# A change to a kernel

A Trainium2 kernel in raw Bass. Each change is traced through the code before it is run; then its result is given, and at the end why.

## The inputs

From the reference program:

~~~python
kernel_name = 'mk_sandwich_d2_jaxref_r8_62d920'
~~~

The reference program's inputs, by name, type and shape:

~~~text
L0_attn_x: float32 [2, 1024, 512]
L0_attn_w1: float32 [512, 512]
L0_attn_w2: float32 [512, 512]
L0_attn_b2: float32 [512]
L0_attn_sparse_mask: float32 [512, 512]
L0_ffn_gate_q: int32 [1376, 512]
L0_ffn_gate_scale: float32 [1376]
L0_ffn_gate_A: float32 [512, 32]
L0_ffn_gate_B: float32 [32, 1376]
L0_ffn_up_q: int32 [1376, 512]
L0_ffn_up_scale: float32 [1376]
L0_ffn_up_A: float32 [512, 32]
L0_ffn_up_B: float32 [32, 1376]
L0_ffn_down_q: int32 [512, 1376]
L0_ffn_down_scale: float32 [512]
L0_ffn_down_A: float32 [1376, 32]
L0_ffn_down_B: float32 [32, 512]
L1_attn_wq: float32 [512, 512]
L1_attn_wk: float32 [128, 512]
L1_attn_wv: float32 [128, 512]
L1_attn_wo: float32 [512, 512]
L1_ffn_A: float32 [8, 16, 512]
L1_ffn_B: float32 [8, 512, 16]
L1_ffn_Wr: float32 [8, 512]
L1_ffn_br: float32 [8]
~~~

## The kernel

This version passes the check below. Parts that the changes do not touch are left out, as marked.

~~~python
from contextlib import ExitStack
import numpy as np
import concourse.bass as bass
from concourse import mybir
F32 = mybir.dt.float32
BF16 = mybir.dt.bfloat16
F16 = mybir.dt.float16
I32 = mybir.dt.int32
ALU = mybir.AluOpType
ACT = mybir.ActivationFunctionType
AXX = mybir.AxisListType.X
ds = bass.ds
P = 128
BATCH, SEQ, D = 2, 1024, 512
TILES = BATCH * SEQ // P
SEQ_TILES = SEQ // P
DC = D // P
INNER = 1376
IT = (INNER + P - 1) // P
I_LAST = INNER - (IT - 1) * P
RANK = 32
Q_ZERO, Q_STEP, LR_SCALE = 7.5, 0.005, 0.02
HEADS, KV, HD = 32, 8, 16
GQ = HEADS // KV
CHUNK = 16
# ... lines 26 to 43 stand in the diff
SLOT = IT * D
UPQ_AT, DOWNQ_AT, GATEQ_AT = REG, REG + SLOT, REG + 2 * SLOT
WD_AT, HT_AT, WQKV_AT = DOWNQ_AT, UPQ_AT, GATEQ_AT
WU_AT = GATEQ_AT + 3 * DC * D
WG_AT = WU_AT + DC * INNER // 2
ATTN0_AT = WG_AT + DC * INNER // 2
GATE_LOW_AT = ATTN0_AT + DC * D
UP_LOW_AT = GATE_LOW_AT + INNER // 2
# ... lines 52 to 59 left out
ARENA = 53100
class Count:
    def __init__(self, sem):
        self.sem, self.total, self.base, self.n = sem, 0, 0, 0
    def enter(self, i, per):
        self.base, self.n, self.per = i * per + self.total, 0, per
    def leave(self, turns):
        assert self.n == self.per, (self.n, self.per)
        self.total += turns * self.per
        self.base, self.n = self.total, 0
    def settle(self):
        self.total, self.base, self.n = self.base + self.n, self.base + self.n, 0
    def mark(self, ins):
        ins.then_inc(self.sem, 1)
        self.n += 1
    def wait(self, eng):
        eng.wait_ge(self.sem, self.base + self.n)
    def wait_apart(self, eng, turnstile):
        self.wait(eng)
        eng.sem_inc(turnstile, 1)
class Mem:
    def __init__(self, nc, ctx):
        self.nc, self.ctx = nc, ctx
        self.arena = ctx.enter_context(nc.sbuf_tensor("arena", [P, ARENA], F32))
        self.banks = [ctx.enter_context(nc.psum_tensor(f"bank{i}", [P, 512], F32)) for i in range(8)]
        self.turnstile, self.last_in = self.sem("turnstile"), self.sem("last_in")
        c = CONST_AT
        self.ident = self.f32(c, P); c += P
        self.causal = self.bf16(c, P); c += P // 2
# ... lines 89 to 94 stand in the diff
        self.sin = self.f32(c, SEQ_TILES * HD); c += SEQ_TILES * HD
        self.eps = self.f32(c, TILES); c += TILES
        self.half = self.f32(c, TILES); c += TILES
# ... lines 98 to 106 left out
        self.rs = [self.f32(c + i, 1) for i in range(2)]; c += 2
        self.ms = [self.f32(c + i, 1) for i in range(2)]; c += 2
# ... lines 109 to 115 stand in the diff
        return self.arena[:, at:at + (n + 1) // 2].bitcast(BF16)[:, 0:n]
    def f16(self, at, n):
        return self.arena[:, at:at + (n + 1) // 2].bitcast(F16)[:, 0:n]
# ... lines 119 to 124 left out
        def take(n, dtype=F32):
            words = n if dtype == F32 else (n + 1) // 2
            view = {F32: self.f32, BF16: self.bf16, F16: self.f16}[dtype](place[0], n)
            place[0] += words
            assert place[0] <= limit, place[0]
            return view
# ... lines 131 to 133 left out
def rstd_all(pool, m, seq, a=0, b=TILES):
    mv = m.mv_next.rearrange("p (t s) -> p t s", s=2)[:, a:b]
    rstd, shift, scaled_mean = m.rstd[:, a:b], m.shift[:, a:b], m.ve16[:, a:b]
    seq.mark(pool.tensor_tensor(out=rstd, in0=mv[:, :, 1], in1=m.eps[:, a:b], op=ALU.add))
    seq.wait(pool)
    seq.mark(pool.tensor_tensor(out=shift, in0=rstd, in1=m.half[:, a:b], op=ALU.pow))
    seq.wait(pool)
    seq.mark(pool.tensor_copy(rstd, shift))
    seq.wait(pool)
    seq.mark(pool.tensor_tensor(out=scaled_mean, in0=mv[:, :, 0], in1=rstd, op=ALU.mult))
    seq.wait(pool)
    return pool.tensor_tensor(out=shift, in0=m.zero16[:, a:b], in1=scaled_mean, op=ALU.subtract)
def branch_stats(dve, m, seq, p, y):
    seq.mark(dve.bn_stats(out=m.stats[p], in_=y))
    seq.wait_apart(dve, m.turnstile)
    return dve.bn_aggr(out=m.mv[p], in_=m.stats[p])
def branch_rstd(pool, m, seq, p):
    seq.mark(pool.tensor_tensor(out=m.ve[p], in0=m.mv[p][:, 1:2], in1=m.eps[:, 0:1], op=ALU.add))
    seq.wait(pool)
    return pool.tensor_tensor(out=m.rs[p], in0=m.ve[p], in1=m.half[:, 0:1], op=ALU.pow)
def branch_add(dve, m, seq, p, y, tile, last=False):
    x = m.x(tile)
    seq.mark(dve.scalar_tensor_tensor(out=m.ms[p], in0=m.mv[p][:, 0:1], scalar=-1.0, in1=m.rs[p],
                                      op0=ALU.mult, op1=ALU.mult))
    seq.mark(dve.scalar_tensor_tensor(out=x, in0=y, scalar=m.rs[p], in1=x, op0=ALU.mult, op1=ALU.add))
    seq.wait(dve)
    if last:
        return dve.tensor_scalar(out=x, in0=x, scalar1=m.ms[p], scalar2=None, op0=ALU.add)
    seq.mark(dve.tensor_scalar(out=x, in0=x, scalar1=m.ms[p], scalar2=None, op0=ALU.add))
    seq.wait_apart(dve, m.turnstile)
    seq.mark(dve.bn_stats(out=m.stats_x[p], in_=x))
    seq.wait_apart(dve, m.turnstile)
    seq.mark(dve.bn_aggr(out=m.mv_x[p], in_=m.stats_x[p]))
    seq.wait(dve)
# ... lines 168 to 174 left out
def load_gated_weights(sp, m, dram, GB, UB, down_scale):
# ... lines 176 to 182 left out
    sp.dma_start(down_scale, dram["down_scale"].unsqueeze(0).to_broadcast([P, D])).then_inc(m.low_in, 16)
def setup_and_sparse(nc, m, s, dram):
# ... lines 185 to 187 left out
    take = m.taker(WORK, DAT_AT)
    xn, xT, y = [take(D) for _ in range(2)], [take(D) for _ in range(2)], [take(D) for _ in range(Y)]
    cst, st16 = take(6 * P), take(6 * TILES)
# ... lines 191 to 209 left out
    dve_seq, pool_seq = Count(s("a_dve_seq")), Count(s("a_pool_seq"))
    with nc.Block() as block:
        @block.sync
        def _(sp):
            for c in range(DC):
                sp.dma_start(W1[:, c * D:(c + 1) * D], dram["w1"][c * P:(c + 1) * P, :]).then_inc(w_in[c], 16)
                sp.dma_start(W2T[:, c * D:(c + 1) * D], dram["w2T"][c * P:(c + 1) * P, :]).then_inc(w_in[c], 16)
                if c == 0:
                    sp.dma_start(cst, dram["consts"][:, 0:6 * P]).then_inc(consts_in, 16)
# ... lines 219 to 222 left out
            for row in (0, 32, 64):
                sp.dma_start(b2[row:row + 1, :], dram["b2"].rearrange("(a d) -> a d", a=1)).then_inc(b2_in, 16)
# ... lines 225 to 233 left out
        def _(pool):
# ... lines 235 to 238 left out
            pool.memset(ones, 1.0).then_inc(consts_ready, 1)
            pool.wait_ge(consts_in, 16)
# ... lines 241 to 246 stand in the diff
            pool.tensor_copy(m.own_chunk, cst[:, 2 * P:3 * P])
            pool.tensor_copy(m.cos, cst[:, 3 * P:4 * P])
            pool.tensor_copy(m.sin, cst[:, 4 * P:5 * P])
            pool.tensor_copy(m.chunk_before, cst[:, 5 * P:5 * P + CPT])
            pool.tensor_copy(m.chunk_own, cst[:, 5 * P + CPT:5 * P + 2 * CPT])
            for first, end in ((0, 4), (4, TILES)):
                pool.wait_ge(x_stats, end)
                rstd_all(pool, m, pool_seq, first, end).then_inc(rstd_ready, 1)
            two = slice(RANK, 2 * RANK)
            def alone(ins):
                pool_seq.mark(ins)
                pool_seq.wait(pool)
# ... lines 259 to 266 left out
            for u in range(TILES // 2):
                for p in range(2):
                    pool.wait_ge(stats_ready, u * 2 + p + 1)
                    branch_rstd(pool, m, pool_seq, p).then_inc(branch_rstd_ready, 1)
# ... lines 271 to 351 left out
        def _(dve):
# ... lines 353 to 368 left out
            two, three = slice(32, 64), slice(64, 65)
# ... lines 370 to 402 left out
def gated(nc, m, s, dram):
    G = 4
    W = [m.f16(at, DC * INNER) for at in (WG_AT, WU_AT)]
    low = [low_factor(m, at) for at in (GATE_LOW_AT, UP_LOW_AT)]
    both_A = m.f32(BOTH_A_AT, DC * 2 * RANK)
    take = m.taker(WORK, DAT_AT)
    xT, high, rest = take(DC * G * P), take(DC * G * P, F16), take(DC * G * P, F16)
# ... lines 410 to 421 left out
    dve_seq, pool_seq = Count(s("b_dve_seq")), Count(s("b_pool_seq"))
# ... lines 423 to 426 left out
    def rows(i):
# ... lines 428 to 434 left out
    with nc.Block() as block:
# ... lines 436 to 559 left out
        def _(dve):
# ... lines 561 to 579 left out
            def part_h(g, i):
                r = rows(i)
                high, rest = halves_of(HT_AT, i)
                dve.wait_ge(h_high_ready, g * IT + (i + 2))
                dve.tensor_tensor(out=rest[0:r, :], in0=h[i % 2][0:r, :], in1=high[0:r, :], op=ALU.subtract).then_inc(h_rest_ready, 1)
            def group(g, last_group):
                for i in range(IT):
                    r = rows(i)
                    for k, out in enumerate((gate[i % 2], up)):
# ... lines 589 to 593 left out
                        dve.scalar_tensor_tensor(out=out[0:r, :], in0=m.banks[k][0:r, :], scalar=m.scales[0:r, k * IT + i:k * IT + i + 1],
                                                 in1=low_sum[k][0:r, :], op0=ALU.mult, op1=ALU.add).then_inc(combined, 1)
# ... lines 596 to 598 left out
                    dve.tensor_tensor(out=h[i % 2][0:r, :], in0=up[0:r, :],
                                      in1=silu[i % 2][0:r, :], op=ALU.mult).then_inc(h_ready, 1)
# ... lines 601 to 625 left out
            def part_down(i):
                r = rows(i)
                high, rest = halves_of(WD_AT, i)
                dve.wait_ge(wd_high_ready, i + 1)
                dve.tensor_tensor(out=rest[0:r, :], in0=wd[i % 2][0:r, :], in1=high[0:r, :], op=ALU.subtract).then_inc(wd_ready, 1)
# ... lines 631 to 640 left out
        def _(pool):
            rstd_all(pool, m, pool_seq).then_inc(rstd_ready, 1)
            pool_seq.settle()
            def group(g, _):
                pool_seq.enter(g, G)
                for t in range(G):
                    pool.wait_ge(stats_ready, g * G + (t + 1))
                    branch_rstd(pool, m, pool_seq, t % 2).then_inc(branch_rstd_ready, 1)
            over_groups(pool, group)
def project(nc, m, s, dram):
    W = m.f32(WQKV_AT, DC * QKV)
    take = m.taker(WORK, ARENA - SEQ)
# ... lines 653 to 660 stand in the diff
    products, raw_ready, v_ready, spun_ready = s("c_products"), s("c_raw"), s("c_v"), s("c_spun")
    rotated_ready, high_ready, high_rows_ready = s("c_rotated"), s("c_high"), s("c_high_rows")
    rows_ready, rows_out = s("c_rows_ready"), [s(f"c_rows_out{b}") for b in range(2)]
    v_blank, rows_in = s("c_v_blank"), s("c_rows_in")
    dve_seq, pool_seq = Count(s("c_dve_seq")), Count(s("c_pool_seq"))
# ... lines 666 to 672 stand in the diff
        return heads(ap[:, HEADS * HD:QK]).unsqueeze(2).to_broadcast([P, KV, n, HD])
# ... lines 674 to 680 stand in the diff
                    to = dram["rows"][b * KV:(b + 1) * KV].rearrange("k p (t w) -> p k t w", t=SEQ_TILES)[:, :, ds(i, 1), :].squeeze(2)
                    sp.wait_ge(high_rows_ready, k + 1)
                    sp.wait_ge(rows_ready, k + 1)
                    sp.dma_start(to[:, :, 0:GQ * ROWS], q_rows[b].rearrange("p (k w) -> p k w", k=KV)).then_inc(rows_out[b], 16)
                    sp.dma_start(to[:, :, GQ * ROWS:], k_rows[b].rearrange("p (k w) -> p k w", k=KV)).then_inc(rows_out[b], 16)
# ... lines 686 to 715 left out
        def _(act):
# ... lines 717 to 719 left out
            def keep(k, b):
                act.wait_ge(turned, k + 1)
                act.activation(xT[b], m.banks[b][:, :], ACT.Copy).then_inc(xT_ready, 1)
            def evacuate(i, b):
# ... lines 724 to 727 left out
                act.activation(raw[b][:, D:QK], m.banks[4 + b][:, 0:QK - D], ACT.Copy).then_inc(raw_ready, 1)
                v = v_all.rearrange("p (b k t c) -> p b k t c", b=BATCH, k=KV, t=SEQ_TILES)[:, b]
                act.activation(v[:, :, ds(i, 1), 0:HD].squeeze(2), heads(m.banks[4 + b][:, QK - D:QKV - D]), ACT.Copy).then_inc(v_ready, 1)
            def cut(i, b):
                k = i * 2 + b
                act.wait_ge(rotated_ready, k + 3)
# ... lines 734 to 740 stand in the diff
            for b in range(2):
                normed(0, b)
# ... lines 743 to 758 left out
        def _(pool):
            v = v_all.rearrange("p (n c) -> p n c", c=32)
            pool.memset(v[:, :, HD + 1:], 0.0)
            pool.memset(v[:, :, HD:HD + 1], 1.0).then_inc(v_blank, 1)
            rstd_all(pool, m, pool_seq).then_inc(rstd_ready, 1)
            pool.sem_inc(rotated_ready, 2)
            for b in range(2):
                pool.sem_inc(rows_out[b], 32)
            pool_seq.settle()
            with pool.Fori(0, SEQ_TILES) as i:
                for b in range(2):
# ... lines 770 to 772 left out
                    pool.sem_inc(m.turnstile, 1)
                    h = HD // 2
                    for lo, hi in ((0, h), (h, 0)):
                        last = pool.tensor_tensor(out=heads(spun[b])[:, :, lo:lo + h], in0=heads(raw[b])[:, :, hi:hi + h],
                                                  in1=sin[:, :, lo:lo + h].to_broadcast([P, QK // HD, h]), op=ALU.mult)
                    last.then_inc(spun_ready, 1)
        @block.vector
# ... lines 780 to 788 stand in the diff
                    dve.wait_ge(raw_ready, k + 1)
                    dve_seq.mark(dve.tensor_tensor(out=heads(rotated[b]), in0=heads(raw[b]),
                                                   in1=cos.to_broadcast([P, QK // HD, HD]), op=ALU.mult))
                    dve_seq.wait(dve)
                    dve.wait_ge(spun_ready, k + 1)
# ... lines 794 to 815 stand in the diff
    spare = m.taker(LWORK, WO_PARTS_AT)
    N = GQ * P
# ... lines 818 to 844 stand in the diff
    mask_ready, minus_ready = s("d_mask"), s("d_minus")
    mask_turned, mask_kept = s("d_mask_turned"), s("d_mask_kept")
# ... lines 847 to 859 stand in the diff
    class Step:
        def __init__(self, t, k):
            self.g, self.at, self.k, self.p = t * 2 + k // SEQ_TILES, k % SEQ_TILES, k, k // SEQ_TILES % 2
            self.i = ORDER[self.at]
# ... lines 864 to 870 stand in the diff
        return [st for st in steps if st.exists], Step(t, 2 * u).g, u % 4
    def is_first(g):
        return isinstance(g, int) and g == 0
    def ring_of_score(st, number):
        closes = 0 if is_first(st.g) else min((st.at + 1) // 2, CLOSES) - CLOSES
        return st.g * RING + (score_at[st.at] + number + closes)
    def ring_of_close(g, place):
        last = isinstance(g, int) and g == GROUPS
        return g * RING + ((0 if last else score_at[2 * place + 1]) + place - CLOSES)
    def bank_of_score(st, number):
        closes = 0 if is_first(st.g) else min((st.at + 1) // 2, CLOSES)
        return (score_at[st.at] + number + closes) % 3
    def closed_bank(g, place):
        return ((0 if isinstance(g, int) and g == GROUPS else score_at[2 * place + 1]) + place) % 3
    def stages(t, u):
# ... lines 886 to 892 stand in the diff
            at = min((first + BURST + 1.7) / (len(tiles) + 1.5), 0.985)
# ... lines 894 to 908 stand in the diff
        places = [(starts[max(n - ahead, 0)] / at if front else 0.99, x) for n, x in enumerate(scores)]
# ... lines 910 to 915 left out
    def over_units(eng, body, seq=None, per=0):
        for u in range(4):
            body(0, u)
        if seq:
            seq.settle()
        with eng.Fori(0, GROUPS // 2 - 1) as t:
            if seq:
                seq.enter(t, per)
            for u in range(4, SEQ_TILES + 4):
                body(t, u)
        if seq:
            seq.leave(GROUPS // 2 - 1)
        for u in range(4, SEQ_TILES + 4):
            body(GROUPS // 2 - 1, u)
    with nc.Block() as block:
        @block.sync
        def _(sp):
            def load_rows(g, p):
                sp.dma_start(staged[p], dram["rows"][ds(g, 1)].squeeze(0)).then_inc(staged_in[p], 16)
            def load_v(g, p):
                sp.dma_start(v_staged[p], m.arena[:, ds(g * (SEQ_TILES * 32) + V_AT, SEQ_TILES * 32)]).then_inc(v_in[p], 16)
            def store(g, p):
                sp.wait_ge(reduced, ring_of_close(g + 1, CLOSES - 1) + 4)
                sp.dma_start(m.arena[:, ds(g * (SEQ_TILES * GQ * HD) + O_AT, SEQ_TILES * GQ * HD)], o_staged[p]).then_inc(stored[p], 16)
# ... lines 940 to 952 left out
            for p in range(2):
                sp.wait_ge(stored[p], 16 * (GROUPS // 2 + 1))
        @block.tensor
        def _(pe):
            def turn_q(st):
# ... lines 958 to 964 stand in the diff
                    pe.wait_ge(top_kept, g * TT + half)
                if half == 0:
# ... lines 967 to 998 stand in the diff
                bank = back_bank[u % 2]
# ... lines 1000 to 1008 stand in the diff
                elif extra:
# ... lines 1010 to 1012 left out
            def weigh(tiles):
                done, at = tiles[-1][0], tiles[-1][1]
                pe.wait_ge(probs_ready, done.g * BK + (back_at[done.at] + at + 3))
# ... lines 1016 to 1025 left out
            def close(t, u):
# ... lines 1027 to 1029 left out
                pe.wait_ge(reduced, ring + 1)
                bank = score_bank[closed_bank(g, place)]
                for n, st in enumerate(steps):
                    last = pe.transpose(bank[:, n * P:(n + 1) * P], ot[st.slot], m.ident)
                last.then_inc(scored, 1)
            def body(t, u):
                for stage, st, n in schedule(t, u):
# ... lines 1037 to 1045 left out
                        masked_score(st, n)
                    elif stage == "burst":
# ... lines 1048 to 1053 stand in the diff
                turn_q(Step(0, k))
            over_units(pe, body)
        @block.scalar
        def _(act):
            act.sem_inc(probs_ready, 2)
# ... lines 1059 to 1074 stand in the diff
                act.wait_ge(summed, st.g * BK + (u + 1))
                act.activation(probs[u % PROBS], back_bank[u % 2][:, :], ACT.Exp, scale=float(HD) ** -0.5).then_inc(probs_ready, 1)
            def keep_sums(st):
                act.wait_ge(summed, st.g * BK + (back_at[st.at + 1] + PROBS))
                act.activation(ot[st.slot], sums[st.k % 2], ACT.Copy).then_inc(ot_ready, 1)
            def body(t, u):
# ... lines 1081 to 1093 left out
            for k in range(2):
                keep_q(Step(0, k))
# ... lines 1096 to 1101 stand in the diff
                steps, g, place = closing(t, u)
                n, inv = len(steps), inverse[place]
                dve.wait_ge(scored, ring_of_close(g, place) + 1)
# ... lines 1105 to 1108 left out
                dve_seq.wait(dve)
# ... lines 1110 to 1114 left out
                last.then_inc(reduced, 1)
            def choose(front):
                p, p4 = front.k % 2, front.k % 4
                i = front.i
                n = (i + 1) * CPT
# ... lines 1120 to 1175 stand in the diff
                for st in front[:1]:
                    choose(st)
                if closing(t, u)[0]:
# ... lines 1179 to 1214 stand in the diff
                    for h in range(GQ):
                        last = pool.tensor_scalar(out=chunk_diag[st.slot][:, h * P:(h + 1) * P], in0=m.ident_bf,
                                                  scalar1=own_dropped[p4][:, h:h + 1], scalar2=NEG, op0=ALU.mult, op1=ALU.mult)
                    last.then_inc(diag_ready, 1)
# ... lines 1219 to 1233 stand in the diff
    sp.dma_start(m.f32(LBT_AT, D), dram["lora_BT"]).then_inc(m.last_in, 16)
    sp.dma_start(m.f32(BR_AT, LORA_H)[0:1, :], dram["br"].rearrange("(a h) -> a h", a=1)).then_inc(m.last_in, 16)
LAST_LOADS = 4
# ... lines 1237 to 1243 left out
WO_UNIT = 64.0
def output_weights(m):
    n = DC * D
    return m.f32(WOT_AT, n), m.f16(WO_PARTS_AT, n), m.f16(WO_PARTS_AT + n // 2, n)
def output_and_routed(nc, m, s, dram):
    (_, wo_high, wo_rest), low_w = output_weights(m), m.f32(LOWW_AT, DC * LOW_N)
    LR = LORA_H * LORA_R
    take = m.taker(LWORK, WO_PARTS_AT)
    two = lambda n: [take(n) for _ in range(2)]
# ... lines 1253 to 1256 left out
    ls, lsT, e, score = two(P), two(P), two(LORA_H), two(LORA_H)
    peak, total, share = two(1), two(1), two(1)
# ... lines 1259 to 1269 left out
    dve_seq, pool_seq = Count(s("e_dve_seq")), Count(s("e_pool_seq"))
# ... lines 1271 to 1276 left out
    with nc.Block() as block:
        @block.sync
        def _(sp):
            def gather(k):
# ... lines 1281 to 1283 left out
                sp.dma_start(o_tile[k % 2].rearrange("p (k c) -> p k c", k=KV), o_all[:, b, :, t, :]).then_inc(gathered[k % 2], 16)
# ... lines 1285 to 1296 left out
        def _(pe):
# ... lines 1298 to 1322 left out
            def low(k):
# ... lines 1324 to 1326 left out
                bank = low_bank[k % 2]
# ... lines 1328 to 1395 left out
        def _(dve):
# ... lines 1397 to 1410 left out
            def shares(k):
# ... lines 1412 to 1417 left out
                dve.tensor_tensor(out=ls[p].rearrange("p (h r) -> p h r", h=LORA_H), in0=low_bank[p][:, 0:LR].rearrange("p (h r) -> p h r", h=LORA_H),
                                  in1=score[p].unsqueeze(2).to_broadcast([P, LORA_H, LORA_R]), op=ALU.mult).then_inc(ls_ready, 1)
            keep_o_rest(0)
            for k in rounds():
                if holds(k - LAG_LS):
                    n = k - LAG_LS
                    dve.wait_ge(low_made, n + 1)
                    dve.tensor_reduce(out=peak[n % 2], in_=low_bank[n % 2][:, LR:LOW_N], axis=AXX, op=ALU.max, negate=True).then_inc(peak_ready, 1)
# ... lines 1426 to 1438 left out
        def _(pool):
            def root(c, k):
# ... lines 1441 to 1443 left out
                pool_seq.wait(pool)
                pool_seq.mark(pool.tensor_tensor(out=rstd[c][p], in0=var[c][p], in1=m.half[:, 0:1], op=ALU.pow))
                pool_seq.wait(pool)
                pool_seq.mark(pool.tensor_tensor(out=mean[c][p], in0=mv[c][p][:, 0:1], in1=rstd[c][p], op=ALU.mult))
                pool_seq.wait(pool)
                pool.tensor_tensor(out=shift[c][p], in0=m.zero16[:, 0:1], in1=mean[c][p], op=ALU.subtract).then_inc(rstd_ready[c], 1)
# ... lines 1450 to 1454 left out
            pool_seq.wait(pool)
# ... lines 1456 to 1469 left out
def shape_constants():
    c = np.zeros((P, 6 * P), np.float32)
    row, col = np.arange(P)[:, None], np.arange(P)[None, :]
# ... lines 1473 to 1479 left out
    sin[:, :HD // 2] *= -1
    lay = lambda t: t.reshape(SEQ_TILES, P, HD).transpose(1, 0, 2).reshape(P, SEQ_TILES * HD)
# ... lines 1482 to 1494 stand in the diff
          "br": "L1_ffn_br"}
def rows_by_chunk(a):
# ... lines 1497 to 1510 left out
def kernel(**inputs):
# ... lines 1512 to 1514 left out
    consts, key_rows = shape_constants()
    arrays = {"consts": consts, "key_rows": key_rows}
    arrays |= {short: np.ascontiguousarray(inputs[name]) for short, name in _NAMES.items()}
    arrays["x"] = arrays["x"].reshape(BATCH * SEQ, D)
    turned = turned_weights({name: np.asarray(a) for name, a in inputs.items() if name.startswith("L")})
# ... lines 1520 to 1526 stand in the diff
    return r.results[0]["out"].reshape(BATCH, SEQ, D)
~~~

## The check

Each version is built for the chip and then run in the instruction-level simulator with its race detector on. The run must end, and the outputs must be finite and agree with the reference within bounds. A version can fail by a data race, a semaphore race, a deadlock, NaN or inf, wrong values, a read of memory that it has not written, or a refusal by the build. The simulator fills memory that was never written with NaN and refuses most reads of bytes that still belong to an earlier tile.

## Change 1, to the kernel above

~~~diff
--- before.py
+++ after.py
@@ -26,18 +26,21 @@
 CPT = P // CHUNK
 TOPK = 8
 PARTS = 3
-ROWS = 6 * HD
+TERMS = 3
+ROWS = TERMS * HD
+MASK_AT = 64
 LORA_H, LORA_R = 8, 16
 EPS = 1e-5
 NEG = -float(2.0 ** 100)
+DROP = -60000.0
 TAKEN = 3e38
 QK = (HEADS + KV) * HD
 QKV = QK + KV * HD
 GROUPS = BATCH * KV
 ST_TILE = (GQ + 1) * ROWS
 ST_W = SEQ_TILES * ST_TILE
-MASK_ROWS = 3 * CPT + PARTS
-KROWS = ROWS + MASK_ROWS
+MASK_ROWS = (SEQ_TILES - 2) * CPT + 1
+KROWS = MASK_AT + MASK_ROWS
 X_AT = 0
 CONST_AT = X_AT + TILES * D
 REG = CONST_AT + 1152
@@ -89,6 +92,7 @@
         self.own_chunk = self.bf16(c, P); c += P // 2
         self.ident_bf = self.bf16(c, P); c += P // 2
         self.ident4 = self.bf16(c, 4 * P); c += 2 * P
+        self.ident_half = self.f16(c, P); c += P // 2
         self.chunk_before = self.f32(c, CPT); c += CPT
         self.chunk_own = self.f32(c, CPT); c += CPT
         self.cos = self.f32(c, SEQ_TILES * HD); c += SEQ_TILES * HD
@@ -109,7 +113,7 @@
         self.stats_x = [self.f32(c + 6 * i, 6) for i in range(2)]; c += 12
         self.mv_x = [self.f32(c + 2 * i, 2) for i in range(2)]; c += 4
         assert c <= REG, c - CONST_AT
-        self.key_aug = [self.bf16(ARENA - (2 - i) * SEQ // 2, SEQ) for i in range(2)]
+        self.key_aug = [self.f16(ARENA - (2 - i) * SEQ // 2, SEQ) for i in range(2)]
     def f32(self, at, n):
         return self.arena[:, at:at + n]
     def bf16(self, at, n):
@@ -241,6 +245,7 @@
             pool.wait_ge(consts_ready, 1)
             pool.tensor_copy(m.ident, cst[:, 0:P]).then_inc(consts_ready, 1)
             pool.tensor_copy(m.ident_bf, cst[:, 0:P])
+            pool.tensor_copy(m.ident_half, cst[:, 0:P])
             for h in range(4):
                 pool.tensor_copy(m.ident4[:, h * P:(h + 1) * P], cst[:, 0:P])
             pool.tensor_copy(m.causal, cst[:, P:2 * P])
@@ -653,8 +658,8 @@
     xn, xT = [take(D) for _ in range(2)], [take(D) for _ in range(2)]
     raw, spun = [take(QK) for _ in range(2)], [take(QK) for _ in range(2)]
     rotated = [take(QK) for _ in range(2)]
-    part = [[take(QK, BF16) for _ in range(PARTS)] for _ in range(2)]
-    q_rows, k_rows = [take(HEADS * ROWS, BF16) for _ in range(2)], [take(KV * ROWS, BF16) for _ in range(2)]
+    part = [[take(QK, F16) for _ in range(2)] for _ in range(2)]
+    q_rows, k_rows = [take(HEADS * ROWS, F16) for _ in range(2)], [take(KV * ROWS, F16) for _ in range(2)]
     key_rows = take(SEQ)
     v_all = m.f32(V_AT, GROUPS * SEQ_TILES * 32)
     rstd_ready, xn_ready, turned, xT_ready = s("c_rstd"), s("c_xn"), s("c_turned"), s("c_xT")
@@ -666,7 +671,7 @@
     def heads(ap):
         return ap.rearrange("p (h d) -> p h d", d=HD)
     def slots(ap):
-        return ap.rearrange("p (h r d) -> p h r d", r=6, d=HD)
+        return ap.rearrange("p (h r d) -> p h r d", r=TERMS, d=HD)
     def q_of(ap, n):
         return heads(ap[:, 0:HEADS * HD]).unsqueeze(2).to_broadcast([P, HEADS, n, HD])
     def k_of(ap, n):
@@ -674,7 +679,7 @@
     with nc.Block() as block:
         @block.sync
         def _(sp):
-            sp.dma_start(key_rows[ROWS:KROWS, :], dram["key_rows"]).then_inc(rows_in, 16)
+            sp.dma_start(key_rows[MASK_AT:KROWS, :], dram["key_rows"]).then_inc(rows_in, 16)
             with sp.Fori(0, SEQ_TILES) as i:
                 for b in range(2):
                     k = i * 2 + b
@@ -734,7 +739,7 @@
                 act.activation(part[b][0], rotated[b], ACT.Copy).then_inc(high_ready, 1)
                 act.wait_ge(rows_out[b], i * 32 + 32)
                 act.wait_ge(high_ready, k + 1)
-                act.activation(slots(q_rows[b])[:, :, 0:3, :], q_of(part[b][0], 3), ACT.Copy).then_inc(high_rows_ready, 1)
+                act.activation(slots(q_rows[b])[:, :, 0:2, :], q_of(part[b][0], 2), ACT.Copy).then_inc(high_rows_ready, 1)
             act.sem_inc(v_ready, 2)
             act.wait_ge(rstd_ready, 1)
             act.wait_ge(v_blank, 1)
@@ -780,9 +785,10 @@
         def _(dve):
             dve.wait_ge(rows_in, 16)
             for k in range(2):
-                dve.tensor_copy(m.key_aug[k][ROWS:KROWS, :], key_rows[ROWS:KROWS, :])
+                dve.memset(m.key_aug[k][32:MASK_AT, :], 0.0)
+                dve.tensor_copy(m.key_aug[k][MASK_AT:KROWS, :], key_rows[MASK_AT:KROWS, :])
             with dve.Fori(0, SEQ_TILES) as i:
-                dve_seq.enter(i, 12)
+                dve_seq.enter(i, 4)
                 cos = m.cos.rearrange("p (t d) -> p t d", d=HD)[:, ds(i, 1), :]
                 for b in range(2):
                     k = i * 2 + b
@@ -794,22 +800,15 @@
                     dve.tensor_tensor(out=rotated[b], in0=rotated[b], in1=spun[b], op=ALU.add).then_inc(rotated_ready, 1)
                 for b in range(2):
                     k = i * 2 + b
-                    high, mid, low = part[b]
+                    high, low = part[b]
                     dve.wait_ge(high_ready, k + 1)
-                    dve_seq.mark(dve.tensor_tensor(out=rotated[b], in0=rotated[b], in1=high, op=ALU.subtract))
-                    dve_seq.wait(dve)
-                    dve_seq.mark(dve.tensor_copy(mid, rotated[b]))
-                    dve_seq.wait(dve)
-                    dve_seq.mark(dve.tensor_tensor(out=low, in0=rotated[b], in1=mid, op=ALU.subtract))
+                    dve_seq.mark(dve.tensor_tensor(out=low, in0=rotated[b], in1=high, op=ALU.subtract))
                     dve.wait_ge(rows_out[b], i * 32 + 32)
                     q, kk = slots(q_rows[b]), slots(k_rows[b])
-                    dve_seq.mark(dve.tensor_copy(kk[:, :, 0:4:3, :], k_of(high, 2)))
-                    dve_seq.mark(dve.tensor_copy(kk[:, :, 5:6, :], k_of(high, 1)))
-                    dve.tensor_copy(kk[:, :, 1:5:3, :], k_of(mid, 2))
-                    dve.tensor_copy(q[:, :, 3:5, :], q_of(mid, 2))
+                    dve.tensor_copy(kk[:, :, 0:3:2, :], k_of(high, 2))
                     dve_seq.wait(dve)
-                    dve.tensor_copy(kk[:, :, 2:3, :], k_of(low, 1))
-                    dve.tensor_copy(q[:, :, 5:6, :], q_of(low, 1)).then_inc(rows_ready, 1)
+                    dve.tensor_copy(kk[:, :, 1:2, :], k_of(low, 1))
+                    dve.tensor_copy(q[:, :, 2:3, :], q_of(low, 1)).then_inc(rows_ready, 1)
             dve_seq.leave(SEQ_TILES)
 def attention(nc, m, s, dram):
     take = m.taker(CWORK, WOT_AT)
@@ -818,27 +817,24 @@
     CLOSES = 3
     BURST, PROBS = 3, 9
     ORDER = [7, 0, 4, 3, 6, 1, 5, 2]
-    query_aug = [take(2 * N if i >= 4 else N, BF16) for i in ORDER]
+    query_aug = [take(N, F16) for _ in ORDER]
     chunk_diag = [take(N, BF16) for _ in ORDER]
-    staged = [take(ST_W, BF16) for _ in range(2)]
+    staged = [take(ST_W, F16) for _ in range(2)]
     v_staged = [spare(SEQ_TILES * 32) for _ in range(2)]
     probs = [take(N) for _ in range(PROBS)]
-    W = [take(GQ * 2 * (MASK_ROWS + 1), BF16) for _ in range(SEQ_TILES)]
+    W = [take(GQ * (MASK_ROWS + 1), F16) for _ in range(SEQ_TILES)]
     cmax = [take(GQ * 64) for _ in range(2)]
     left = [take(GQ * 64) for _ in range(2)]
     top = [take(GQ * TOPK) for _ in range(4)]
     own = [spare(GQ * CPT) for _ in range(4)]
     own_dropped = [take(GQ) for _ in range(4)]
-    minus = [take(GQ) for _ in range(2)]
-    minus_rest = [take(GQ) for _ in range(2)]
     ot = [spare(P) for _ in ORDER]
     inverse = [take(4 * GQ) for _ in range(CLOSES)]
     o_staged = [spare(SEQ_TILES * GQ * HD) for _ in range(2)]
-    neg_one, one_row = take(GQ), take(GQ)
+    neg_one = take(GQ)
     key_aug = m.key_aug
     score_bank, back_bank, turn_bank = m.banks[0:3], m.banks[3:5], m.banks[5]
     sums = [m.banks[6 + i][:, 0:P] for i in range(2)]
-    turn_bf = turn_bank[:, :].bitcast(BF16)
     staged_in, v_in, stored = ([s(f"d_{name}{p}") for p in range(2)] for name in ("staged", "v_in", "stored"))
     top_turned, top_kept = s("d_top_turned"), s("d_top_kept")
     scored, reduced = s("d_scored"), s("d_reduced")
@@ -847,13 +843,17 @@
     masked_scored, probs_ready, summed = s("d_masked_scored"), s("d_probs"), s("d_summed")
     ot_ready = s("d_ot")
     w_blank, top_ready, own_ready, diag_ready = s("d_w_blank"), s("d_top"), s("d_own"), s("d_diag")
-    wo_parted = s("d_wo_parted")
-    dve_seq, pool_seq = Count(s("d_dve_seq")), Count(s("d_pool_seq"))
-    halves = [1 if (i + 1) * P <= 512 else 2 for i in range(SEQ_TILES)]
-    score_at = [GQ * sum(halves[i] for i in ORDER[:n]) for n in range(SEQ_TILES + 1)]
+    query_blank = s("d_query_blank")
+    dve_seq = Count(s("d_dve_seq"))
     back_at = [sum(i + 1 for i in ORDER[:n]) for n in range(SEQ_TILES + 1)]
+    score_at = back_at
     drops_at = [sum(i >= 2 for i in ORDER[:n]) for n in range(SEQ_TILES)]
     SC, BK, TT = score_at[-1], back_at[-1], SEQ_TILES + 2
+    def pieces(i, m):
+        L = (i + 1) * P
+        return [(h, max(m * N - h * L, 0), min((m + 1) * N - h * L, L)) for h in range(GQ) if h * L < (m + 1) * N and (h + 1) * L > m * N]
+    def last_bank(i, h):
+        return ((h + 1) * (i + 1) * P - 1) // N
     RING = SC + CLOSES
     assert RING % 3 == 0 and BK % PROBS == 0 and BK % 2 == 0
     PAIR = 2 * SEQ_TILES
@@ -864,7 +864,6 @@
             self.n, self.q = t * PAIR + k, t + k // PAIR
             self.exists = not isinstance(t, int) or 0 <= t * PAIR + k < GROUPS * SEQ_TILES
             self.slot = k % SEQ_TILES
-            self.two = self.i >= 4
     def closing(t, u):
         first = {0: 4, 1: 3, 2: 3}.get(u % 4)
         steps = [Step(t, k) for k in range(2 * (u - first), 2 * (u - 2))] if first else []
@@ -886,7 +885,7 @@
         return [[st for st in (Step(t, 2 * (u - n)), Step(t, 2 * (u - n) + 1)) if st.exists] for n in (0, 1, 2, 3, -1)]
     def schedule(t, u):
         front, mid, back, end, after = stages(t, u)
-        scores = [("score", st, n) for st in front for n in range(GQ * halves[st.i])]
+        scores = [("score", st, m) for st in front for m in range(st.i + 1)]
         tiles = [(st, j) for st in back for j in range(st.i + 1)]
         backs = [(n / (len(tiles) + 1.5), ("masked", *tile)) for n, tile in enumerate(tiles)]
         for first in range(0, len(tiles), BURST):
@@ -894,15 +893,14 @@
             backs.append((at, ("burst", tiles[first:first + BURST], 0)))
         backs += [(f, ("sums", st, 0)) for f, st in zip((0.05, 0.12), end)]
         if closing(t, u)[0]:
-            scores.insert(GQ * halves[front[0].i] if front else 0, ("close", None, 0))
+            scores.insert(front[0].i + 1 if front else 0, ("close", None, 0))
         ahead, choice = 1, 1.6
         at, starts = 0.0, []
         for kind, st, n in scores:
             starts.append(at)
             if kind == "score":
-                half = n % halves[st.i]
-                at += 0.25 + min((st.i + 1) * P - half * 512, 512) / 1000
-                if n == GQ * halves[st.i] - 1:
+                at += 0.65
+                if n == st.i:
                     at += choice if st.i >= 2 else 0.2
             else:
                 at += 0.5
@@ -958,7 +956,7 @@
                 pe.wait_ge(top_kept, st.g * TT + (2 + st.at))
                 for h in range(GQ):
                     at = st.i * ST_TILE + h * ROWS
-                    last = pe.transpose(turn_bf[0:ROWS, h * P:(h + 1) * P], staged[st.p][:, at:at + ROWS], m.ident_bf)
+                    last = pe.matmul(turn_bank[0:ROWS, h * P:(h + 1) * P], staged[st.p][:, at:at + ROWS], m.ident_half, start=True, stop=True)
                 last.then_inc(top_turned, 1)
             def turn_k(g, p, q, half, first):
                 if not first:
@@ -967,32 +965,30 @@
                     pe.wait_ge(staged_in[p], q * 16 + 16)
                 for c in range(4):
                     at = (half * 4 + c) * ST_TILE + GQ * ROWS
-                    last = pe.transpose(turn_bf[0:ROWS, c * P:(c + 1) * P], staged[p][:, at:at + ROWS], m.ident_bf)
+                    last = pe.matmul(turn_bank[0:ROWS, c * P:(c + 1) * P], staged[p][:, at:at + ROWS], m.ident_half, start=True, stop=True)
                 last.then_inc(top_turned, 1)
             def turn_mask(st):
                 if not (isinstance(st.n, int) and st.n == 0):
                     pe.wait_ge(mask_kept, st.n)
                 pe.wait_ge(minus_ready, st.n + 1)
                 pe.wait_ge(mask_ready, st.n + 1)
-                w = W[st.i].rearrange("p (h f r) -> p h f r", h=GQ, f=2)
+                w = W[st.i].rearrange("p (h r) -> p h r", h=GQ)
                 for h in range(GQ):
-                    for f in range(1 + st.two):
-                        last = pe.transpose(turn_bf[ROWS:KROWS, f * N + h * P:f * N + (h + 1) * P],
-                                            w[:, h, f, 0:MASK_ROWS], m.ident_bf)
+                    last = pe.matmul(turn_bank[MASK_AT:KROWS, h * P:(h + 1) * P], w[:, h, 0:MASK_ROWS], m.ident_half, start=True, stop=True)
                 last.then_inc(mask_turned, 1)
             def score(st, number):
                 ring = ring_of_score(st, number)
-                h, half = divmod(number, halves[st.i])
-                k0, k1 = half * 512, min((st.i + 1) * P, (half + 1) * 512)
                 bank = score_bank[bank_of_score(st, number)]
-                diagonal = k1 == (st.i + 1) * P
-                if h == 0 and half == 0:
+                if number == 0:
                     pe.wait_ge(top_kept, st.g * TT + (3 + st.at))
                 pe.wait_ge(reduced, ring + 1)
-                last = pe.matmul(bank[:, 0:k1 - k0], query_aug[st.slot][0:ROWS, h * P:(h + 1) * P], key_aug[st.p][0:ROWS, k0:k1],
-                                 start=True, stop=not diagonal)
-                if diagonal:
-                    last = pe.matmul(bank[:, k1 - k0 - P:k1 - k0], m.ident_bf, m.causal, start=False, stop=True)
+                for h, k0, k1 in pieces(st.i, number):
+                    at = h * (st.i + 1) * P + k0 - number * N
+                    diagonal = k1 == (st.i + 1) * P
+                    last = pe.matmul(bank[:, at:at + k1 - k0], query_aug[st.slot][0:ROWS, h * P:(h + 1) * P], key_aug[st.p][0:ROWS, k0:k1],
+                                     start=True, stop=not diagonal)
+                    if diagonal:
+                        last = pe.matmul(bank[:, at + k1 - k0 - P:at + k1 - k0], m.ident_bf, m.causal, start=False, stop=True)
                 last.then_inc(scored, 1)
             def masked_score(st, j):
                 u = back_at[st.at] + j
@@ -1000,9 +996,8 @@
                 if j == 0:
                     pe.wait_ge(mask_kept, st.n + 1)
                 pe.wait_ge(probs_ready, st.g * BK + (u + 1))
-                f = int(st.two and j >= 4)
                 extra = j == st.i or (j == st.i - 1 and st.i >= 2)
-                last = pe.matmul(bank[:, :], key_aug[st.p][0:KROWS, j * P:(j + 1) * P], query_aug[st.slot][0:KROWS, f * N:(f + 1) * N],
+                last = pe.matmul(bank[:, :], key_aug[st.p][0:KROWS, j * P:(j + 1) * P], query_aug[st.slot][0:KROWS, :],
                                  start=True, stop=not extra)
                 if j == st.i:
                     last = pe.matmul(bank[:, :], m.causal, m.ident4, start=False, stop=True)
@@ -1048,6 +1043,7 @@
                         weigh(st)
                     elif stage == "close":
                         close(t, u)
+            pe.wait_ge(query_blank, 1)
             turn_k(0, 0, 0, 0, True)
             turn_k(0, 0, 0, 1, False)
             for k in range(2):
@@ -1059,16 +1055,13 @@
             act.sem_inc(ot_ready, 2)
             def keep_k(g, p, half):
                 act.wait_ge(top_turned, g * TT + (half + 1))
-                act.activation(key_aug[p][0:ROWS, half * 512:(half + 1) * 512], turn_bf[0:ROWS, 0:N], ACT.Copy).then_inc(top_kept, 1)
+                act.activation(key_aug[p][0:ROWS, half * 512:(half + 1) * 512], turn_bank[0:ROWS, 0:N], ACT.Copy).then_inc(top_kept, 1)
             def keep_q(st):
                 act.wait_ge(top_turned, st.g * TT + (3 + st.at))
-                if st.two:
-                    act.activation(query_aug[st.slot][0:ROWS, N:2 * N], turn_bf[0:ROWS, 0:N], ACT.Copy)
-                act.activation(query_aug[st.slot][0:ROWS, 0:N], turn_bf[0:ROWS, 0:N], ACT.Copy).then_inc(top_kept, 1)
+                act.activation(query_aug[st.slot][0:ROWS, :], turn_bank[0:ROWS, 0:N], ACT.Copy).then_inc(top_kept, 1)
             def keep_mask(st):
                 act.wait_ge(mask_turned, st.n + 1)
-                n = (1 + st.two) * N
-                act.activation(query_aug[st.slot][ROWS:KROWS, 0:n], turn_bf[ROWS:KROWS, 0:n], ACT.Copy).then_inc(mask_kept, 1)
+                act.activation(query_aug[st.slot][MASK_AT:KROWS, :], turn_bank[MASK_AT:KROWS, 0:N], ACT.Copy).then_inc(mask_kept, 1)
             def exponent(st, j):
                 u = back_at[st.at] + j
                 act.wait_ge(masked_scored, st.g * BK + (u + 1))
@@ -1096,6 +1089,9 @@
             over_units(act, body)
         @block.vector
         def _(dve):
+            for slot in range(SEQ_TILES):
+                last = dve.memset(query_aug[slot][32:MASK_AT, :], 0.0)
+            last.then_inc(query_blank, 1)
             dve.sem_inc(reduced, 3)
             dve.wait_ge(w_blank, 1)
             def finish(t, u):
@@ -1120,56 +1116,62 @@
                 cm, lf, tp = cmax[p], left[p], top[p4]
                 if not (isinstance(front.n, int) and front.n < 4):
                     dve.wait_ge(minus_ready, front.n - 3)
-                chunks = lambda x, h: x[:, h * 64:h * 64 + n]
-                def reduce(h):
-                    for half in range(halves[i]):
-                        number = h * halves[i] + half
-                        k0, k1 = half * 512, min((i + 1) * P, (half + 1) * 512)
-                        dve.wait_ge(scored, ring_of_score(front, number) + 1)
-                        dve.tensor_reduce(out=cm[:, h * 64 + k0 // CHUNK:h * 64 + k1 // CHUNK],
-                                          in_=score_bank[bank_of_score(front, number)][:, 0:k1 - k0].rearrange("p (c d) -> p c d", d=CHUNK),
-                                          axis=AXX, op=ALU.max).then_inc(reduced, 1)
+                chunks = lambda x, h: x[:, h * n:(h + 1) * n]
+                def reduce(number):
+                    per = N // CHUNK
+                    dve.wait_ge(scored, ring_of_score(front, number) + 1)
+                    dve.tensor_reduce(out=cm[:, number * per:(number + 1) * per],
+                                      in_=score_bank[bank_of_score(front, number)][:, :].rearrange("p (c d) -> p c d", d=CHUNK),
+                                      axis=AXX, op=ALU.max).then_inc(reduced, 1)
+                def peak(number):
+                    per = GQ // (i + 1)
+                    dve.wait_ge(scored, ring_of_score(front, number) + 1)
+                    dve.tensor_reduce(out=tp.rearrange("p (h c) -> p h c", h=GQ)[:, number * per:(number + 1) * per, 0:1],
+                                      in_=score_bank[bank_of_score(front, number)][:, :].rearrange("p (h d) -> p h d", h=per),
+                                      axis=AXX, op=ALU.max).then_inc(reduced, 1)
                 def best(h):
-                    dve.wait_ge(reduced, ring_of_score(front, (h + 1) * halves[i]) + 3)
+                    dve.wait_ge(reduced, ring_of_score(front, last_bank(i, h) + 1) + 3)
                     dve.sem_inc(m.turnstile, 1)
                     dve_seq.mark(dve.max(out=tp[:, h * TOPK:(h + 1) * TOPK], in_=chunks(cm, h)))
                 def drop(h):
                     dve_seq.mark(dve.match_replace(out=chunks(lf, h), in_to_replace=tp[:, h * TOPK:(h + 1) * TOPK],
                                                    in_values=chunks(cm, h), imm_value=TAKEN))
+                if i < 2:
+                    for number in range(i + 1):
+                        peak(number)
+                    dve.wait_ge(reduced, ring_of_score(front, i + 1) + 3)
+                    dve.sem_inc(top_ready, 1)
+                    dve.sem_inc(mask_ready, 1)
+                    return
+                for number in range(i + 1):
+                    reduce(number)
+                    for h in range(GQ):
+                        if last_bank(i, h) == number - 1:
+                            best(h)
                 for h in range(GQ):
-                    reduce(h)
-                    if h >= 1:
-                        best(h - 1)
-                best(GQ - 1)
+                    if last_bank(i, h) == i:
+                        best(h)
                 dve_seq.wait(dve)
                 dve.sem_inc(top_ready, 1)
-                if i < 2:
-                    dve.sem_inc(mask_ready, 1)
-                    return
                 for h in range(GQ):
                     drop(h)
                 dve_seq.wait(dve)
-                w = W[i].rearrange("p (h f r) -> p h f r", h=GQ, f=2)
-                lh = lf.rearrange("p (h c) -> p h c", h=GQ)
+                w = W[i].rearrange("p (h r) -> p h r", h=GQ)
+                lh = lf[:, 0:GQ * n].rearrange("p (h c) -> p h c", h=GQ)
                 near = lh[:, :, (i - 1) * CPT:i * CPT]
                 wide = lambda c: c.unsqueeze(1).to_broadcast([P, GQ, CPT])
                 own3 = own[p4].rearrange("p (h c) -> p h c", h=GQ)
                 dve_seq.mark(dve.scalar_tensor_tensor(out=own3, in0=near, scalar=1e38, in1=wide(m.chunk_own),
                                                       op0=ALU.is_lt, op1=ALU.mult))
-                f, c = ((i - 1) - 1) // 3, ((i - 1) - 1) % 3 * CPT
+                c = (i - 2) * CPT
                 if i >= 3:
-                    a = min(i - 2, 3) * CPT
-                    dve.tensor_scalar(out=w[:, :, 0, 0:a], in0=lh[:, :, CPT:CPT + a], scalar1=1e38, scalar2=NEG,
-                                      op0=ALU.is_lt, op1=ALU.mult)
-                if i >= 6:
-                    a = (i - 5) * CPT
-                    dve.tensor_scalar(out=w[:, :, 1, 0:a], in0=lh[:, :, 4 * CPT:4 * CPT + a], scalar1=1e38, scalar2=NEG,
+                    dve.tensor_scalar(out=w[:, :, 0:c], in0=lh[:, :, CPT:CPT + c], scalar1=1e38, scalar2=DROP,
                                       op0=ALU.is_lt, op1=ALU.mult)
                 dve_seq.wait(dve)
                 if not (isinstance(front.n, int) and front.n < 4):
                     dve.wait_ge(minus_ready, front.n - 2)
                 dve.tensor_reduce(out=own_dropped[p4].unsqueeze(2), in_=own3, axis=AXX, op=ALU.add).then_inc(own_ready, 1)
-                dve.scalar_tensor_tensor(out=w[:, :, f, c:c + CPT], in0=near, scalar=1e38, in1=wide(m.chunk_before),
+                dve.scalar_tensor_tensor(out=w[:, :, c:c + CPT], in0=near, scalar=1e38, in1=wide(m.chunk_before),
                                          op0=ALU.is_lt, op1=ALU.mult).then_inc(mask_ready, 1)
             def body(t, u):
                 front = stages(t, u)[0]
@@ -1179,36 +1181,23 @@
                     finish(t, u)
                 for st in front[1:]:
                     choose(st)
-            over_units(dve, body, dve_seq, PAIR * GQ + 2 * CLOSES + 2 * (SEQ_TILES - 2) * (GQ + 1))
+            over_units(dve, body, dve_seq, 2 * CLOSES + 2 * (SEQ_TILES - 2) * (2 * GQ + 1))
         @block.gpsimd
         def _(pool):
             for i in range(SEQ_TILES):
                 pool.memset(W[i], 0.0)
-            pool.memset(one_row, 1.0)
             pool.memset(neg_one, -1.0).then_inc(w_blank, 1)
             pool.sem_inc(summed, PROBS)
             for p in range(2):
                 pool.sem_inc(stored[p], 16)
             pool.wait_ge(w_blank, 1)
             def mask_parts(st):
-                p, p4 = st.k % 2, st.k % 4
+                p4 = st.k % 4
                 pool.wait_ge(top_ready, st.n + 1)
-                w = W[st.i].rearrange("p (h f r) -> p h f r", h=GQ, f=2)
+                w = W[st.i].rearrange("p (h r) -> p h r", h=GQ)
                 tp = top[p4].rearrange("p (h c) -> p h c", h=GQ)
-                c = 3 * CPT
-                both = lambda x: x.unsqueeze(2).unsqueeze(3).to_broadcast([P, GQ, 2, 1])
-                slot = lambda n: w[:, :, :, c + n:c + n + 1]
-                one = lambda n: w[:, :, 0, c + n:c + n + 1]
-                mi, re = minus[p].unsqueeze(2), minus_rest[p].unsqueeze(2)
-                minus1 = neg_one.unsqueeze(2)
-                pool_seq.mark(pool.tensor_tensor(out=mi, in0=tp[:, :, 0:1], in1=minus1, op=ALU.mult))
-                pool_seq.mark(pool.tensor_tensor(out=slot(0), in0=both(tp[:, :, 0]), in1=both(neg_one), op=ALU.mult))
-                pool_seq.wait(pool)
-                pool_seq.mark(pool.tensor_tensor(out=re, in0=mi, in1=one(0), op=ALU.subtract))
-                pool_seq.wait(pool)
-                pool_seq.mark(pool.tensor_tensor(out=slot(1), in0=both(minus_rest[p]), in1=both(one_row), op=ALU.mult))
-                pool_seq.wait(pool)
-                pool.tensor_tensor(out=slot(2), in0=both(minus_rest[p]), in1=w[:, :, :, c + 1:c + 2], op=ALU.subtract).then_inc(minus_ready, 1)
+                pool.tensor_tensor(out=w[:, :, MASK_ROWS - 1:MASK_ROWS], in0=tp[:, :, 0:1], in1=neg_one.unsqueeze(2),
+                                   op=ALU.mult).then_inc(minus_ready, 1)
                 if st.i >= 2:
                     pool.wait_ge(own_ready, st.g * (SEQ_TILES - 2) + (drops_at[st.at] + 1))
                     pool.sem_inc(m.turnstile, 1)
@@ -1219,15 +1208,7 @@
             def body(t, u):
                 for st in stages(t, u)[0]:
                     mask_parts(st)
-            over_units(pool, body, pool_seq, PAIR * 4)
-            wo, wo_high, wo_rest = output_weights(m)
-            pool.wait_ge(m.last_in, 16 * LAST_LOADS)
-            pool_seq.mark(pool.tensor_scalar(out=wo, in0=wo, scalar1=WO_UNIT, scalar2=None, op0=ALU.mult))
-            pool_seq.wait(pool)
-            pool_seq.mark(pool.tensor_copy(wo_high, wo))
-            pool_seq.wait(pool)
-            pool.tensor_tensor(out=wo_rest, in0=wo, in1=wo_high, op=ALU.subtract).then_inc(wo_parted, 1)
-            pool.wait_ge(wo_parted, 1)
+            over_units(pool, body)
 def load_last_weights(sp, m, dram):
     sp.dma_start(m.f32(WOT_AT, DC * D), dram["woT"]).then_inc(m.last_in, 16)
     sp.dma_start(m.f32(LOWW_AT, DC * LOW_N), dram["low_w"]).then_inc(m.last_in, 16)
@@ -1482,13 +1463,13 @@
     c[:, 3 * P:4 * P] = lay(np.cos(emb).astype(np.float32))
     c[:, 4 * P:5 * P] = lay(sin)
     ch = np.arange(CPT)[None, :]
-    c[:, 5 * P:5 * P + CPT] = np.where(ch < row // CHUNK, np.float32(NEG), np.float32(0))
+    c[:, 5 * P:5 * P + CPT] = np.where(ch < row // CHUNK, np.float32(DROP), np.float32(0))
     c[:, 5 * P + CPT:5 * P + 2 * CPT] = ch == row // CHUNK
     k = np.zeros((MASK_ROWS, SEQ), np.float32)
     for j in range(1, SEQ_TILES - 1):
         for ch in range(CPT):
-            k[(j - 1) % 3 * CPT + ch, j * P + ch * CHUNK:j * P + (ch + 1) * CHUNK] = 1
-    k[3 * CPT:, :] = 1
+            k[(j - 1) * CPT + ch, j * P + ch * CHUNK:j * P + (ch + 1) * CHUNK] = 1
+    k[MASK_ROWS - 1:, :] = 1
     return c, k
 _NAMES = {"x": "L0_attn_x", "w1": "L0_attn_w1", "b2": "L0_attn_b2", "mask": "L0_attn_sparse_mask",
           "gate_B": "L0_ffn_gate_B", "up_B": "L0_ffn_up_B", "down_scale": "L0_ffn_down_scale", "down_B": "L0_ffn_down_B",
@@ -1520,7 +1501,7 @@
     arrays |= {name: np.ascontiguousarray(a) for name, a in turned.items()}
     dram = {n: nc.dram_tensor(f"in_{n}", a.shape, mybir.dt.from_np(a.dtype), kind="ExternalInput").ap()
             for n, a in arrays.items()}
-    dram["rows"] = nc.dram_tensor("qk_rows", (GROUPS, P, ST_W), BF16).ap()
+    dram["rows"] = nc.dram_tensor("qk_rows", (GROUPS, P, ST_W), F16).ap()
     dram["out"] = nc.dram_tensor("out", (BATCH * SEQ, D), F32, kind="ExternalOutput").ap()
     program(nc, dram)
     r = run_bass_kernel_spmd(nc, [{f"in_{n}": a for n, a in arrays.items()}], core_ids=[0])
~~~

### Trace

1. The diff, in order.
 - Constants: `TERMS=3`, `ROWS=48`, `MASK_AT=64`, `DROP=-60000.0`, `MASK_ROWS=49`, `KROWS=113`.
 - `Mem`: new `ident_half`; `key_aug` becomes F16.
 - Sparse block: the pool fills `ident_half`.
 - `project`: F16 `part`, `q_rows`, `k_rows`; three terms per head; `key_rows` from partition 64; memset of `key_aug` rows 32:64; `enter(i, 4)`.
 - `attention` buffers: smaller `query_aug` and `W`; `minus`, `minus_rest`, `one_row`, `turn_bf`, `wo_parted` and `pool_seq` go; `query_blank` is new.
 - Scores: packed into full banks by `pieces`; `score_at = back_at`.
 - PE turns: transposes become matmuls into fp32 `turn_bank` (bank 5).
 - ACT keeps: read `turn_bank`.
 - DVE: `reduce(number)`, `peak`, `best`, `drop`, and a new count for `over_units`.
 - Pool: one minus instruction per step; the tail that scales and splits `wo` is deleted.
 - Host: `DROP` in the constants, new key rows, F16 DRAM rows.

2. Constant space. `ident_half` adds 64 words before `assert c <= REG`. Printed entries reach about 944 words after `half`, of the 1152 allowed. Lines 98 to 106 are left out, so the total cannot be formed. Elsewhere buffers shrink: `query_aug` from 12·256 to 8·256 words, and `W[i]` from 112 to 100 words.

3. Project counts. Per trip the first loop marks once per `b` (the cos product) and the second once per `b` (`low`), which makes 4 and agrees with `enter(i, 4)`. Slots: k gets high in 0 and 2 (`0:3:2`) and low in 1; q gets high in 0:2 (ACT) and low in 2. The products are hh, h·l, l·h, and every slot is written. `rotated[b]` is rewritten only in a later trip, after DVE has waited on `high_ready`, so ACT's read is done.

4. Who writes the gap rows 48:64 that `masked_score` contracts over `0:KROWS`? Key side: `dve.memset(m.key_aug[k][32:MASK_AT, :], 0.0)` in the earlier block. Query side: `dve.memset(query_aug[slot][32:MASK_AT, :], 0.0)` with `query_blank`. PE waits for `query_blank` before its first `turn_k`, and ACT's `keep_q` into 0:48 follows through `top_turned`. That closes both the unwritten gap and the overlap at rows 32:48.

5. Bank 5. `turn_q` writes partitions 0:48 (quadrants 0, 1), and `turn_mask` writes 64:113 (quadrants 2, 3). The Trainium skill's PSUM page makes the collision and the `first_mm` region per bank and 32-partition quadrant, so ACT's mask read does not meet a q turn. Four heads of 128 fp32 columns fill exactly 512.

6. Packed scores. For i=7, L=1024: bank 0 holds head 0 columns 0:512, bank 1 its 512:1024 with the diagonal, up to 8 banks. For i=2, L=384: bank 0 holds head 0 (0:384, diagonal at 256:384) and head 1 columns 0:128; bank 2 ends with head 3. Does a second `start=True` in the bank destroy an open sum? The causal matmul follows its own piece before the next piece starts, so the sum is complete; clearing bits leaves data in place. Closed.

7. Ring. Total steps SC = 1+…+8 = 36, RING = 39, 39 % 3 = 0, 36 % 9 = 0 and 36 % 2 = 0. `reduced` starts at 3; finishing ring index r makes it r+4. `best(h)` waits for `ring_of_score(front, last_bank+1)+3`, which is that value. The close sits after `front[0].i + 1` scores, and DVE runs `finish` after `choose(front[0])`, so the orders match.

8. DVE counts. For i≥2: 4 `best`, 4 `drop`, 1 `own3`, that is 9 = 2·GQ+1; six such tiles, two groups, plus 2·3 closes. That equals the argument. For i<2 `peak` marks nothing. i=0 gives one bank of 4 heads, i=1 two banks of 2 heads, so `tp[:, :, 0:1]` is written for all heads, and the `reduced` wait precedes `top_ready`.

9. Mask rows. i=7: far chunks in columns 0:40, near in 40:48, minus in 48; host rows `(j-1)*CPT+ch` for j=1..6 agree. `DROP` lies within fp16. The rounded minus in fp16 shifts every key of a query alike, so it cancels in the normalised sums. Reuse of `top[p4]` is covered by `minus_ready` at `front.n - 3`; reuse of `own_dropped` by `front.n - 2`, whose pool instruction comes after the older `chunk_diag` reads on each core.

10. The deleted pool tail. It held `wait_ge(m.last_in, 16 * LAST_LOADS)`, `wo *= WO_UNIT`, `tensor_copy(wo_high, wo)` and the subtraction into `wo_rest`, then the `wo_parted` wait. Does another line write `wo_high` and `wo_rest`? `load_last_weights` loads only fp32 `woT` at WOT_AT and the small tables. `output_and_routed` still takes `(_, wo_high, wo_rest)`, discarding the fp32 form. No added line in the diff writes the parts. A second in-place scaling in the output phase of the passing version would have multiplied by 64 twice, so a hidden duplicate is unlikely, though its body is partly left out.

11. What those bytes hold. `spare` and the output phase's `take` stop at `WO_PARTS_AT`, so no attention or output work buffer from these takers fills the region. The region is either never written, hence NaN in the simulator, or holds earlier phases' bytes. Earlier work buffers are largely fp32; read as fp16, the low halves of fp32 words include exponent fields of all ones, which are NaN or inf. Finite wrong weights are the alternative if the bytes were 16-bit data.

12. The lost `last_in` wait also covered the loads of low_w, `lora_BT` and `br`. Whether the output phase waits for `last_in` itself stands in lines left out, so an unordered read there is possible but not shown.

13. Weighing: the attention rewrite holds at each place tested. The certain fault is step 10: the output projection's fp16 weights have no writer on any schedule. With fp32 leftovers or unwritten bytes read as fp16, the forecast is NaN or inf reaching the output, with a race on the last loads or wrong finite values as the lesser possibilities.

Verdict before the run: it produces NaN or inf (chance of passing: 10 in 100).

### Result

The version read memory that it had not written, or went out of bounds.

~~~text
RuntimeError: Attempt to read data for sbuf tensor arena (id: 6) accessed memory that's partially uninitialized
~~~

## Trying a fix

Step 10 found this fault, with steps 11 and 12 on its consequences. The partially uninitialized bytes of `arena` (id: 6) are likely `wo_high` and `wo_rest` at `WO_PARTS_AT`. The repair restores the pool tail, with its `last_in` wait, under one semaphore.

~~~diff
--- before.py
+++ after.py
@@ -845,5 +845,5 @@
     w_blank, top_ready, own_ready, diag_ready = s("d_w_blank"), s("d_top"), s("d_own"), s("d_diag")
     query_blank = s("d_query_blank")
-    dve_seq = Count(s("d_dve_seq"))
+    dve_seq, wo_seq = Count(s("d_dve_seq")), Count(s("d_wo_parted"))
     back_at = [sum(i + 1 for i in ORDER[:n]) for n in range(SEQ_TILES + 1)]
     score_at = back_at
@@ -1210,4 +1210,12 @@
                     mask_parts(st)
             over_units(pool, body)
+            wo, wo_high, wo_rest = output_weights(m)
+            pool.wait_ge(m.last_in, 16 * LAST_LOADS)
+            wo_seq.mark(pool.tensor_scalar(out=wo, in0=wo, scalar1=WO_UNIT, scalar2=None, op0=ALU.mult))
+            wo_seq.wait(pool)
+            wo_seq.mark(pool.tensor_copy(wo_high, wo))
+            wo_seq.wait(pool)
+            wo_seq.mark(pool.tensor_tensor(out=wo_rest, in0=wo, in1=wo_high, op=ALU.subtract))
+            wo_seq.wait(pool)
 def load_last_weights(sp, m, dram):
     sp.dma_start(m.f32(WOT_AT, DC * D), dram["woT"]).then_inc(m.last_in, 16)
~~~

Both fp16 parts are written from loaded, scaled weights before the attention block ends, and each dependent pool instruction waits for the one before. `wo_seq` counts 1, 2, 3 outside any loop, so no base is stale; no buffer is added, and the semaphores return to the number of the passing version. The remaining risk is a second fault in the attention rewrite, since the message names no instruction and the fp16 mask had not been shown to reach the end of a run. Chance of passing: 85 in 100.

The patched version passed the check.

The run confirms that the split weights were the missing write: the message is gone and the outputs agree in the simulator (not run on a chip). The patch cures the fault and takes back only the deletion; the attention rewrite stays whole. The reader of the bytes stands in left-out lines, so the try inferred it, as its "likely" says. The returned `last_in` wait was not tested apart from the split.

## Why change 1 failed

The deciding rule is the check's: a read of memory that was not written is refused. Before the change the pool wrote both fp16 parts, behind its waits, ahead of the output phase that takes them.

A chip would be harmed: by the code, nothing computes the weight parts there, so the projection would use leftover bytes (not run).

The trace in hindsight. The verdict to fail was right, but the form of the failure was not: the forecast was NaN or inf, and the read was refused first. Step 10 decided it, by finding no writer for `wo_high` and `wo_rest`.

Step 11 agrees with the check that bytes never written hold NaN in the simulator, but it passes over the rule that a read of them is refused. Step 13 is therefore false in "NaN or inf reaching the output": the read stopped the run.

Read with the repair, the message suggests that the region was partly unwritten, a mixture that step 11's either-or leaves out. Whether the wait that step 12 saw lost left a read unordered rests on left-out lines; the patched version has the wait again. Step 8's closes also rest on left-out lines of `finish`. The passing run supports the attention rewrite in the simulator only.

To carry over. When a rewrite deletes a block, list every buffer that block wrote and check that each one that the remaining code still reads has another writer. Where none exists and the bytes may be unwritten, expect the check to refuse the read before any NaN reaches an output.
